# A whole transformer sandwich block (masked 16-head attention, layernorms, picked expert layer) in raw Bass, with a token-based recorder that emits per-engine programs and semaphores

A Trainium2 kernel in raw Bass, reviewed for correctness before it was run.

## The reference

~~~python
import numpy as np
import jax
import jax.numpy as jnp
def _softmax(x, axis=-1):
    return jax.nn.softmax(x, axis=axis)
def _gelu(x):
    return jax.nn.gelu(x, approximate=True)
def _silu(x):
    return jax.nn.silu(x)
def _sigmoid(x):
    return jax.nn.sigmoid(x)
def _layernorm(x, axis=-1, eps=1e-05):
    m = jnp.mean(x, axis=axis, keepdims=True)
    v = jnp.var(x, axis=axis, keepdims=True)
    return (x - m) / jnp.sqrt(v + eps)
def _scatter_add(tgt, idx, src, axis=0):
    return tgt.at[idx].add(src)
def _segment_sum(src, seg, n):
    return jax.ops.segment_sum(src, seg, n)
kernel_name = 'mk_sandwich_d1_jaxref_r2_826f98'
def setup_inputs(seed: int=0):
    np.random.seed(seed)
    _w = jnp.asarray
    def _L0_attn_setup():
        import math
        import jax, jax.numpy as jnp
        import numpy as np
        N_HEAD = 16
        STEP_DIM = 4
        def _make_mask(T):
            m = jnp.tril(jnp.ones((T, T), dtype=jnp.float32))
            cols = jnp.arange(T)
            keep_col = cols % STEP_DIM != STEP_DIM - 1
            return m * keep_col[None, :].astype(jnp.float32)
        key = jax.random.key(seed)
        ks = jax.random.split(key, 9)
        B, T, C = (2, 1024, 512)
        s = 1.0 / math.sqrt(C)
        return {'x': jax.random.normal(ks[0], (B, T, C), dtype=jnp.float32), 'Wq': jax.random.normal(ks[1], (C, C), dtype=jnp.float32) * s, 'bq': jnp.zeros((C,), dtype=jnp.float32), 'Wk': jax.random.normal(ks[2], (C, C), dtype=jnp.float32) * s, 'bk': jnp.zeros((C,), dtype=jnp.float32), 'Wv': jax.random.normal(ks[3], (C, C), dtype=jnp.float32) * s, 'bv': jnp.zeros((C,), dtype=jnp.float32), 'Wp': jax.random.normal(ks[4], (C, C), dtype=jnp.float32) * s, 'bp': jnp.zeros((C,), dtype=jnp.float32)}
    _L0_attn_in = _L0_attn_setup()
    def _L0_ffn_setup():
        import jax, jax.numpy as jnp
        import numpy as np
        NUM_OPS, B, T, D = (8, 8, 256, 512)
        key = jax.random.key(seed)
        k1, k2, k3, k4 = jax.random.split(key, 4)
        x = jax.random.normal(k1, (B, T, D), dtype=jnp.float32)
        W = jax.random.normal(k2, (NUM_OPS, D, D), dtype=jnp.float32) * 0.02
        b = jnp.zeros((NUM_OPS, D), dtype=jnp.float32)
        logits = 0.001 * jax.random.normal(k3, (NUM_OPS,), dtype=jnp.float32)
        u = jax.random.uniform(k4, (NUM_OPS,), dtype=jnp.float32, minval=1e-06, maxval=1.0 - 1e-06)
        return {'x': x, 'W': W, 'b': b, 'logits': logits, 'u': u}
    _L0_ffn_in = _L0_ffn_setup()
    _d = {'L0_attn_x': _L0_attn_in['x'], 'L0_attn_Wq': _L0_attn_in['Wq'], 'L0_attn_bq': _L0_attn_in['bq'], 'L0_attn_Wk': _L0_attn_in['Wk'], 'L0_attn_bk': _L0_attn_in['bk'], 'L0_attn_Wv': _L0_attn_in['Wv'], 'L0_attn_bv': _L0_attn_in['bv'], 'L0_attn_Wp': _L0_attn_in['Wp'], 'L0_attn_bp': _L0_attn_in['bp'], 'L0_ffn_W': _L0_ffn_in['W'], 'L0_ffn_b': _L0_ffn_in['b'], 'L0_ffn_logits': _L0_ffn_in['logits'], 'L0_ffn_u': _L0_ffn_in['u']}
    _x0 = _d['L0_attn_x']
    _d['L0_attn_x'] = jax.random.normal(jax.random.fold_in(jax.random.key(seed), 1), (4, 2048, 512), dtype=_x0.dtype)
    del _x0
    return _d
def reference(L0_attn_x, L0_attn_Wq, L0_attn_bq, L0_attn_Wk, L0_attn_bk, L0_attn_Wv, L0_attn_bv, L0_attn_Wp, L0_attn_bp, L0_ffn_W, L0_ffn_b, L0_ffn_logits, L0_ffn_u):
    def _L0_attn_ref(x, Wq, bq, Wk, bk, Wv, bv, Wp, bp):
        import math
        import jax, jax.numpy as jnp
        import numpy as np
        N_HEAD = 16
        STEP_DIM = 4
        def _make_mask(T):
            m = jnp.tril(jnp.ones((T, T), dtype=jnp.float32))
            cols = jnp.arange(T)
            keep_col = cols % STEP_DIM != STEP_DIM - 1
            return m * keep_col[None, :].astype(jnp.float32)
        B, T, C = x.shape
        H = N_HEAD
        D = C // H
        def heads(y):
            return y.reshape(B, T, H, D).transpose(0, 2, 1, 3)
        q = heads(x @ Wq + bq)
        k = heads(x @ Wk + bk)
        v = heads(x @ Wv + bv)
        att = jnp.einsum('bhtd,bhsd->bhts', q, k) * (1.0 / math.sqrt(D))
        mask = _make_mask(T)
        att = jnp.where(mask[None, None, :, :] == 0, -jnp.inf, att)
        att = jax.nn.softmax(att, axis=-1)
        y = jnp.einsum('bhts,bhsd->bhtd', att, v)
        y = y.transpose(0, 2, 1, 3).reshape(B, T, C)
        return y @ Wp + bp
    def _L0_ffn_ref(x, W, b, logits, u):
        import jax, jax.numpy as jnp
        import numpy as np
        NUM_OPS, B, T, D = (8, 8, 256, 512)
        gumbel = -jnp.log(-jnp.log(u))
        idx = jnp.argmax(jax.nn.log_softmax(logits) + gumbel)
        out = jnp.einsum('btd,de->bte', x, W[idx]) + b[idx]
        return out
    x = L0_attn_x
    x = x + _layernorm(_L0_attn_ref(_layernorm(x, axis=-1), L0_attn_Wq, L0_attn_bq, L0_attn_Wk, L0_attn_bk, L0_attn_Wv, L0_attn_bv, L0_attn_Wp, L0_attn_bp), axis=-1)
    x = x + _layernorm(_L0_ffn_ref(_layernorm(x, axis=-1), L0_ffn_W, L0_ffn_b, L0_ffn_logits, L0_ffn_u), axis=-1)
    return x
_drawn_inputs = setup_inputs
def setup_inputs(seed=0):
    import zlib
    import numpy as np
    out = dict(_drawn_inputs(seed))
    spreads = {'L0_attn_bq': (0.0, 0.1),
     'L0_attn_bk': (0.0, 0.1),
     'L0_attn_bv': (0.0, 0.1),
     'L0_attn_bp': (0.0, 0.1),
     'L0_ffn_b': (0.0, 0.1)}
    factors = {}
    for name, (base, spread) in spreads.items():
        noise = np.random.default_rng([zlib.crc32(name.encode()), seed]).standard_normal(out[name].shape)
        drawn = base * np.exp(spread * noise) if base else spread * noise
        out[name] = jnp.asarray(drawn.astype(out[name].dtype))
    for name, factor in factors.items():
        out[name] = (out[name] * factor).astype(out[name].dtype)
    return out
~~~

## The kernel

A first version; none has passed the check yet.

The kernel computes x + LN(attention(LN(x))) and then x + LN(expert(LN(x))) for four sequences of 2048 tokens, in blocks of 512 tokens. Dense products use fp16 high and low halves with power-of-two scales to reach near-fp32 accuracy. Every fourth key is dropped by compaction, the row maximum is subtracted through two extra contraction rows, and causal masks are added by identity matmuls. A small recorder collects instructions with wait tokens in one sequential trace and plays them back per engine, so that the previous block's output projection and expert layer and the next block's layernorm fill gaps in the attention loop.

~~~python
import concourse.bass as bass
from concourse import mybir
from contextlib import ExitStack
def sandwich_block(nc, x, Wq, bq, Wk, bk, Wv, bv, Wp, bp, Wf, bf, logits, uni, cf, cb, out):
    F32 = mybir.dt.float32
    F16 = mybir.dt.float16
    BF16 = mybir.dt.bfloat16
    I32 = mybir.dt.int32
    U32 = mybir.dt.uint32
    ALU = mybir.AluOpType
    ACT = mybir.ActivationFunctionType
    AX = mybir.AxisListType
    RMAX = bass.bass_isa.ReduceOp.max
    NB, T, C = x.shape
    H, D = 16, 32
    NJ = T // 512
    NU = NB * NJ
    MW = 176
    T0 = (0, 168, 336)
    EPS = 1e-5
    XS = 256.0
    SM = float(2.0 ** 15)
    ctx = ExitStack()
    with ctx:
        def sb(name, shape, dt):
            return ctx.enter_context(nc.sbuf_tensor(name, shape, dt))
        WH = sb("WH", [128, 5, 4, 512], F16)
        WL = sb("WL", [128, 5, 4, 512], F16)
        KST = sb("KST", [128, H, 384 * NJ], F16)
        QST = sb("QST", [128, H, 512], F16)
        V = sb("V", [128, 3 * NJ, 512], F32)
        XB = sb("XB", [128, 4, 512], F32)
        XTH = sb("XTH", [128, 4, 512], F16)
        XTL = sb("XTL", [128, 4, 512], F16)
        XCH = sb("XCH", [128, 4, 384], F16)
        XCL = sb("XCL", [128, 4, 384], F16)
        QKH = sb("QKH", [128, 2, 512], F16)
        QKL = sb("QKL", [128, 2, 512], F16)
        SC = sb("SC", [128, 4, 512], F32)
        P = sb("P", [128, 2, 4, 512], F32)
        OTH = sb("OTH", [128, 4, 512], F16)
        OTL = sb("OTL", [128, 4, 512], F16)
        YX = sb("YX", [128, 4, 512], F32)
        XR = sb("XR", [128, 2, 512], F32)
        Z = sb("Z", [128, 4, 512], F32)
        BPB = sb("BPB", [128, 512], F32)
        BFB = sb("BFB", [128, 512], F32)
        IDF = sb("IDF", [128, 128], F32)
        CB = sb("CB", [128, 128 + 96 + 3 * MW], BF16)
        ONES = sb("ONES", [128, 32], F32)
        MP = sb("MP", [128, NJ, 4, 4, 4], F32)
        MX = sb("MX", [128, 2, 4, 4], F32)
        MROW = sb("MROW", [4, 2, 2, 512], F16)
        M32 = sb("M32", [4, 2, 512], F32)
        STA = sb("STA", [128, 4, 4, 6], F32)
        MV = sb("MV", [128, 4, 4, 2], F32)
        RR = sb("RR", [128, 4, 4, 4], F32)
        NHALF = sb("NHALF", [128, 4], F32)
        BIA = sb("BIA", [128, 3, 4], F32)
        BIS = sb("BIS", [128, 3, 4], F32)
        WM = sb("WM", [128, 8], F32)
        WMA = sb("WMA", [128, 8], F32)
        PW = sb("PW", [128, 8], F32)
        BD = sb("BD", [128, 3], F32)
        SW = sb("SW", [128, 8], F32)
        SS = sb("SS", [128, 3], F32)
        CO = sb("CO", [128, 8], F32)
        EX = sb("EX", [128, 2], F32)
        G8 = sb("G8", [1, 10, 8], F32)
        GI = sb("GI", [1, 8], U32)
        IDB = CB[:, 0:128]
        MASKM = CB[:, 128:224]
        MASKT = [CB[:, 224 + MW * i:224 + MW * (i + 1)] for i in range(3)]
        psS = ctx.enter_context(nc.psum_tensor("psS", [128, 4, 512], F32))
        psO = ctx.enter_context(nc.psum_tensor("psO", [128, 512], F32))
        psU = ctx.enter_context(nc.psum_tensor("psU", [128, 512], F32))
        psG = ctx.enter_context(nc.psum_tensor("psG", [128, 2, 512], F32))
        sems, counts = {}, {}
        prog = {"pe": [], "act": [], "dve": [], "gp": [], "sp": []}
        def put(eng, fn, waits=(), sig=None):
            tok = None
            if sig:
                if sig not in sems:
                    sems[sig] = ctx.enter_context(nc.semaphore(sig))
                    counts[sig] = 0
                counts[sig] += 16 if eng == "sp" else 1
                tok = (sig, counts[sig])
            prog[eng].append((tuple(w for w in waits if w), fn, sig))
            return tok
        def play(eng, e):
            seen = {}
            for waits, fn, sig in prog[eng]:
                for s, v in waits:
                    if seen.get(s, 0) < v:
                        e.wait_ge(sems[s], v)
                        seen[s] = v
                i = fn(e)
                if sig:
                    i.then_inc(sems[sig], 16 if eng == "sp" else 1)
        def dma(o, i, waits=(), sig=None):
            return put("sp", lambda e: e.dma_start(o, i), waits, sig)
        def act(o, i, f, waits, sig, bias=0.0, scale=1.0):
            return put("act", lambda e: e.activation(o, i, f, bias=bias, scale=scale), waits, sig)
        def ts(eng, o, i, s1, s2, op0, op1, waits, sig):
            return put(eng, lambda e: e.tensor_scalar(o, i, s1, s2, op0, op1), waits, sig)
        def tt(eng, o, a, b, op, waits, sig):
            return put(eng, lambda e: e.tensor_tensor(o, a, b, op), waits, sig)
        def stt(o, a, s, b, op0, op1, waits, sig):
            return put("dve", lambda e: e.scalar_tensor_tensor(out=o, in0=a, scalar=s, in1=b, op0=op0, op1=op1),
                       waits, sig)
        def mm(o, l, r, start, stop, waits=(), sig=None):
            return put("pe", lambda e: e.matmul(o, l, r, start=start, stop=stop), waits, sig)
        def tr(o, i, ident, waits=(), sig=None):
            return put("pe", lambda e: e.transpose(o, i, ident), waits, sig)
        gfree = [[], []]
        gat = [0]
        def gslot():
            k = gat[0] % 2
            gat[0] += 1
            return k, gfree[k]
        scfree = [[], [], [], []]
        scat = [0]
        def scslot():
            k = scat[0] % 4
            scat[0] += 1
            return k, scfree[k]
        consts = []
        consts.append(dma(IDF[:, :], cf, sig="d_cf"))
        consts.append(dma(CB[:, :], cb, sig="d_cb"))
        stage = [P[:, 0, :, :], P[:, 1, :, :], YX[:, :, :], Z[:, :, :], XB[:, :, :]]
        g8 = lambda k: G8[0:1, k, :]
        dl = dma(g8(0), logits[None, :], sig="d_lg")
        du = dma(g8(1), uni[None, :], sig="d_lu")
        dW = [dma(stage[n], w.rearrange("(k p) n -> p k n", p=128), sig=f"d_w{n}")
              for n, w in enumerate((Wq, Wk, Wv, Wp))]
        for n, b in enumerate((bq, bk, bv)):
            db = put("sp", lambda e, n=n, b=b: e.dma_start(BIA[:, n, :], b.rearrange("(k p) -> p k", p=128),
                                                           allow_slow_non_contiguous=True), (), "d_b")
        dbp = dma(BPB[:, :], bp[None, :].broadcast_to([128, 512]), sig="d_bp")
        t = act(g8(2), g8(1), ACT.Ln, [du], "a_p")
        tln = act(g8(2), g8(2), ACT.Ln, [t], "a_p", scale=-1.0)
        t = put("dve", lambda e: e.max(g8(3), g8(0)), [dl], "v_p")
        t = ts("dve", g8(4), g8(0), G8[0:1, 3, 0:1], None, ALU.subtract, ALU.bypass, [t], "v_p")
        t = put("act", lambda e: e.activation(g8(5), g8(4), ACT.Exp, accum_out=G8[0:1, 6, 0:1]), [t], "a_p")
        t = act(G8[0:1, 6, 1:2], G8[0:1, 6, 0:1], ACT.Ln, [t], "a_p")
        t = ts("dve", g8(7), g8(4), G8[0:1, 6, 1:2], None, ALU.subtract, ALU.bypass, [t], "v_p")
        t = tt("dve", g8(7), g8(7), g8(2), ALU.subtract, [t, tln], "v_p")
        t = put("dve", lambda e: e.max(g8(8), g8(7)), [t], "v_p")
        t = put("dve", lambda e: e.max_index(GI[0:1, :], g8(8), g8(7)), [t], "v_p")
        pick = {}
        def load_expert(e):
            i = e.value_load(GI[0:1, 0:1], min_val=0, max_val=7)
            return e.dma_start(stage[4], Wf[bass.ds(i, 1), :, :].rearrange("a (k p) n -> p (a k) n", p=128))
        def load_expert_bias(e):
            i = e.value_load(GI[0:1, 0:1], min_val=0, max_val=7)
            return e.dma_start(BFB[:, :], bf[bass.ds(i, 1), :].broadcast_to([128, 512]))
        dW.append(put("sp", load_expert, [t], "d_w4"))
        dbf = put("sp", load_expert_bias, [t], "d_bf")
        put("dve", lambda e: e.memset(ONES[:, :], 1.0), (), "v_c")
        put("dve", lambda e: e.memset(NHALF[:, :], -0.5), (), "v_c")
        put("dve", lambda e: e.memset(WM[:, :], 0.0), (), "v_c")
        put("dve", lambda e: e.memset(MP[:, :, :, :, :], -3.0e38), (), "v_c")
        put("dve", lambda e: e.memset(QST[96:128, :, :], 0.0), (), "v_c")
        t = put("dve", lambda e: e.memset(KST[96:128, :, :], 0.0), (), "v_c")
        ready = put("dve", lambda e: e.memset(KST[96:98, :, :], SM), [t], "v_c")
        for n in range(5):
            t = put("dve", lambda e, n=n: e.tensor_reduce(WM[:, n:n + 1], stage[n].rearrange("p k n -> p (k n)"),
                                                          AX.X, ALU.max, apply_absolute_value=True),
                    [dW[n], ready], "v_p")
        for n in range(3):
            t = put("dve", lambda e, n=n: e.tensor_reduce(WM[:, 5 + n:6 + n], BIA[:, n, :], AX.X, ALU.max,
                                                          apply_absolute_value=True), [db, ready], "v_p")
        t = put("gp", lambda e: e.partition_all_reduce(WMA[:, :], WM[:, :], 128, RMAX), [t], "g_c")
        t = ts("dve", WMA[:, :], WMA[:, :], 1e-18, None, ALU.max, ALU.bypass, [t], "v_p")
        def pow2(o, i, waits):
            return ts("dve", o.bitcast(I32), i.bitcast(I32), 0x7F800000, None, ALU.bitwise_and, ALU.bypass,
                      waits, "v_p")
        t = pow2(PW[:, 0:5], WMA[:, 0:5], [t])
        t1 = put("dve", lambda e: e.reciprocal(SW[:, 0:5], PW[:, 0:5]), [t], "v_p")
        tsw = ts("dve", SW[:, 0:5], SW[:, 0:5], 2.0 ** 14, None, ALU.mult, ALU.bypass, [t1], "v_p")
        t = stt(BD[:, :], WMA[:, 0:3], float(C), WMA[:, 5:8], ALU.mult, ALU.add, [t], "v_p")
        t = pow2(BD[:, :], BD[:, :], [t])
        t = put("dve", lambda e: e.reciprocal(SS[:, :], BD[:, :]), [t], "v_p")
        t0 = ts("dve", SS[:, 0:2], SS[:, 0:2], 2.0 ** 11, None, ALU.mult, ALU.bypass, [t], "v_p")
        t = ts("dve", SS[:, 2:3], SS[:, 2:3], 2.0 ** 14, None, ALU.mult, ALU.bypass, [t0], "v_p")
        t = ts("dve", CO[:, 0:5], PW[:, 0:5], 2.0 ** -14, None, ALU.mult, ALU.bypass, [t], "v_p")
        t = ts("dve", CO[:, 5:8], CO[:, 0:3], 1.0 / XS, None, ALU.mult, ALU.bypass, [t], "v_p")
        t = tt("dve", CO[:, 0:2], CO[:, 5:7], SS[:, 0:2], ALU.mult, [t], "v_p")
        t = ts("dve", CO[:, 2:3], CO[:, 7:8], 1.0, None, ALU.mult, ALU.bypass, [t], "v_p")
        t = ts("dve", CO[:, 4:5], CO[:, 4:5], 1.0 / XS, None, ALU.mult, ALU.bypass, [t], "v_p")
        t = put("dve", lambda e: e.reciprocal(EX[:, 0:1], SS[:, 2:3]), [t], "v_p")
        t = tt("dve", CO[:, 3:4], CO[:, 3:4], EX[:, 0:1], ALU.mult, [t], "v_p")
        for n in range(3):
            t = ts("dve", BIS[:, n, :], BIA[:, n, :], SS[:, n:n + 1], None, ALU.mult, ALU.bypass, [t], "v_p")
        t = tt("dve", EX[:, 0:1], SS[:, 0:1], SS[:, 1:2], ALU.mult, [t], "v_p")
        t = put("dve", lambda e: e.reciprocal(EX[:, 1:2], EX[:, 0:1]), [t], "v_p")
        tsc = ts("dve", EX[:, 1:2], EX[:, 1:2], float(D) ** -0.5, None, ALU.mult, ALU.bypass, [t], "v_p")
        wtok = []
        for n in range(5):
            w1 = act(WH[:, n, :, :], stage[n], ACT.Copy, [tsw], "a_w", scale=SW[:, n:n + 1])
            wtok.append(stt(WL[:, n, :, :].rearrange("p k n -> p (k n)"), stage[n].rearrange("p k n -> p (k n)"),
                            SW[:, n:n + 1], WH[:, n, :, :].rearrange("p k n -> p (k n)"),
                            ALU.mult, ALU.subtract, [w1], "v_w"))
        wall = wtok[-1]
        pe_ready = [("d_cf", 16), ("d_cb", 16), ready, wall, tsc]
        class St:
            pass
        st = St()
        st.xb_free = [wall]
        st.xt_free = []
        st.xc_free = []
        st.xc_ready = None
        st.xt_ready = None
        st.qk_free = [[], []]
        st.qk_at = 0
        st.qst_free = [[None] for _ in range(4)]
        st.kst_free = [None]
        st.v_free = [None]
        st.q_in = {}
        st.k_in = {}
        st.v_in = {}
        st.m_in = {}
        st.p_free = [[wall], [wall]]
        st.s_free = [None, None]
        st.o_free = []
        st.ot_free = []
        st.yx_free = [wall]
        st.z_free = [wall]
        st.xr_free = [[], []]
        st.mrow_free = [[], []]
        st.mx_free = [None, None]
        st.ot = {}
        st.pair = 0
        st.step = 0
        st.pend = None
        st.mcount = 0
        st.ln = 0
        def factors(k, src, scale, toks):
            ta = None
            for r in range(4):
                ta = put("dve", lambda e, r=r: e.bn_aggr(MV[:, k, r, :], STA[:, k, r, :]), toks, "v_ln")
            tb = ts("dve", RR[:, k, 0, :], MV[:, k, :, 1], EPS, None, ALU.add, ALU.bypass, [ta], "v_ln")
            tc = tt("gp", RR[:, k, 1, :], RR[:, k, 0, :], NHALF[:, :], ALU.pow, [tb], "g_ln")
            td = ts("dve", RR[:, k, 2, :], RR[:, k, 1, :], scale, None, ALU.mult, ALU.bypass, [tc], "v_ln")
            return stt(RR[:, k, 3, :], MV[:, k, :, 0], -1.0, RR[:, k, 2, :], ALU.mult, ALU.mult, [td], "v_ln")
        def stats(k, r, src, waits):
            return put("dve", lambda e: e.bn_stats(STA[:, k, r, :], src), waits, "v_ln")
        def normed(k, r, o, i, waits, sig="g_n"):
            return ts("gp", o, i, RR[:, k, 2, r:r + 1], RR[:, k, 3, r:r + 1], ALU.mult, ALU.add, waits, sig)
        def transposed(src_toks):
            tl = None
            for kt in range(4):
                k, fr = gslot()
                tp = None
                for r in range(4):
                    tp = tr(psG[:, k, 128 * r:128 * r + 128], XB[:, r, 128 * kt:128 * kt + 128], IDF[:, :],
                            pe_ready[0:2] + [src_toks[r]] + fr, "p_g")
                th = act(XTH[:, kt, :], psG[:, k, :], ACT.Copy, [tp] + st.xt_free, "a_g")
                tl = tt("dve", XTL[:, kt, :], psG[:, k, :], XTH[:, kt, :], ALU.subtract, [th], "v_g")
                gfree[k] = [tl]
                st.xb_free = [tp]
                yield
            st.xt_ready = tl
        def ln1(u):
            b, j = divmod(u, NJ)
            td = dma(XB[:, :, :], x[b, 512 * j:512 * j + 512, :].rearrange("(r p) c -> p r c", p=128),
                     st.xb_free, "d_x")
            for r in range(4):
                t = stats(0, r, XB[:, r, :], [td])
            yield
            f = factors(0, None, XS, [t])
            n = [normed(0, r, XB[:, r, :], XB[:, r, :], [f]) for r in range(4)]
            yield
            yield
            for _ in transposed(n):
                yield
            v4 = lambda a: a[:, :, :].rearrange("p k (g f) -> p (k g) f", f=4)[:, :, 0:3]
            v3 = lambda a: a[:, :, :].rearrange("p k (g f) -> p (k g) f", f=3)
            for o, i in ((XCH, XTH), (XCL, XTL)):
                st.xc_ready = ts("gp", v3(o), v4(i), 1.0, 0.0, ALU.mult, ALU.add, [st.xt_ready] + st.xc_free, "g_x")
            yield
        def proj3(o, lh, ll, rh, rl, waits):
            tp = None
            n = 0
            for kt in range(4):
                for l, r in ((lh, rh), (ll, rh), (lh, rl)):
                    tp = mm(o, l(kt), r(kt), n == 0, n == 11, waits if n == 0 else (), "p_g" if n == 11 else None)
                    n += 1
            return tp
        def project_qk(u, mt, which):
            j = u % NJ
            n = 384 if which else 512
            k, fr = gslot()
            c = slice(128 * mt, 128 * mt + 128)
            rh, rl = ((XCH, XCL) if which else (XTH, XTL))
            tp = proj3(psG[:, k, 0:n], lambda kt: WH[:, which, kt, c], lambda kt: WL[:, which, kt, c],
                       lambda kt: rh[:, kt, :], lambda kt: rl[:, kt, :],
                       pe_ready + fr + [st.xc_ready, st.xt_ready])
            if which:
                st.xc_free = [tp]
            else:
                st.xt_free = [tp]
            s, sfr = scslot()
            i = st.qk_at % 2
            st.qk_at += 1
            ta = act(SC[:, s, 0:n], psG[:, k, 0:n], ACT.Identity, [tp] + sfr, "a_g",
                     bias=BIS[:, which, mt:mt + 1], scale=CO[:, which:which + 1])
            gfree[k] = [ta]
            tg = ts("gp", QKH[:, i, 0:n], SC[:, s, 0:n], 1.0, 0.0, ALU.mult, ALU.add, [ta] + st.qk_free[i], "g_q")
            tv = tt("dve", QKL[:, i, 0:n], SC[:, s, 0:n], QKH[:, i, 0:n], ALU.subtract, [tg], "v_q")
            scfree[s] = [tv]
            w = st.kst_free if which else st.qst_free[mt]
            rows = ((QKH, 0), (QKL, 32), (QKH, 64)) if which else ((QKH, 0), (QKH, 32), (QKL, 64))
            td = None
            for src, p0 in rows:
                for a in range(4):
                    dst = (KST[p0:p0 + 32, 4 * mt + a, 384 * j:384 * j + 384] if which
                           else QST[p0:p0 + 32, 4 * mt + a, :])
                    td = dma(dst, src[32 * a:32 * a + 32, i, 0:n], [tv] + w, f"d_{'qk'[which]}{mt}")
            st.qk_free[i] = [td]
            (st.k_in if which else st.q_in)[mt] = td
        def project_v(u):
            j = u % NJ
            for a in range(3):
                k, fr = gslot()
                c = slice(128 * a, 128 * a + 128)
                tp = proj3(psG[:, k, :], lambda kt: XCH[:, kt, c], lambda kt: XCL[:, kt, c],
                           lambda kt: WH[:, 2, kt, :], lambda kt: WL[:, 2, kt, :],
                           pe_ready + fr + [st.xc_ready])
                st.xc_free = [tp]
                tv = act(V[:, 3 * j + a, :], psG[:, k, :], ACT.Copy, [tp] + st.v_free, "a_v", scale=CO[:, 2:3])
                gfree[k] = [tv]
                st.v_in[u] = tv
                yield
        def chunks(w):
            out_, at = [], 0
            while w - at > 512:
                n = min(512, w - at - 96)
                out_.append((at, n))
                at += n
            out_.append((at, w - at))
            return out_
        def maxima(u, g):
            j = u % NJ
            tv = None
            first = [st.q_in[g], st.k_in[g]] + pe_ready
            for r in range(4):
                for a in range(4):
                    h = 4 * g + a
                    cs = chunks(384 * j + 96 * (r + 1))
                    for ci, (c0, n) in enumerate(cs):
                        k, fr = gslot()
                        last = ci == len(cs) - 1
                        tp = mm(psG[:, k, 0:n], QST[0:96, h, 128 * r:128 * r + 128], KST[0:96, h, c0:c0 + n],
                                True, not last, first + fr, None if last else "p_g")
                        if last:
                            tp = mm(psG[:, k, n - 96:n], IDB, MASKM, False, True, (), "p_g")
                        tv = put("dve", lambda e, k=k, n=n, r=r, a=a, ci=ci: e.tensor_reduce(
                            MP[:, j, r, a, ci:ci + 1], psG[:, k, 0:n], AX.X, ALU.max), [tp, ready], "v_m")
                        gfree[k] = [tv]
                        yield
            i = st.mcount % 2
            st.mcount += 1
            tm = put("dve", lambda e: e.tensor_reduce(
                MX[:, i, :, :].rearrange("p r a -> p (r a)"), MP[:, j, :, :, :].rearrange("p r a c -> p (r a) c"),
                AX.X, ALU.max), [tv, st.mx_free[i]], "v_m")
            yield
            k, fr = gslot()
            for r in range(4):
                tp = tr(psG[0:4, k, 128 * r:128 * r + 128], MX[:, i, r, :], IDF[:, :], [tm] + fr, "p_g")
            st.mx_free[i] = tp
            ta = act(M32[:, i, :], psG[0:4, k, :], ACT.Copy, [tp] + st.mrow_free[i], "a_m", scale=-1.0 / SM)
            gfree[k] = [ta]
            tg = put("gp", lambda e: e.tensor_scalar(MROW[:, i, 0, :], M32[:, i, :], 1.0, 0.0, ALU.mult, ALU.add),
                     [ta], "g_m")
            tv = tt("dve", MROW[:, i, 1, :], M32[:, i, :], MROW[:, i, 0, :], ALU.subtract, [tg], "v_m")
            td = None
            for a in range(4):
                for l in range(2):
                    td = dma(QST[96 + l:97 + l, 4 * g + a, :], MROW[a:a + 1, i, l, :],
                             [tv, ready] + st.qst_free[g], f"d_m{g}")
            st.mrow_free[i] = [td]
            st.m_in[g] = td
            yield
        def pv(item):
            u, g, sb_, t0, buf, first, last, toks = item
            tp = None
            for which in range(2):
                for a in range(4):
                    h = 4 * g + a
                    ps = psU if which else psO
                    l = ONES[:, :] if which else V[:, sb_, 32 * h:32 * h + 32]
                    w = list(toks) + [st.v_in[u]] + (st.o_free if first else [])
                    tp = mm(ps[32 * a:32 * a + 32, t0:512], l, P[:, buf, a, t0:512], first, last, w,
                            "p_pv" if which and a == 3 else None)
            st.p_free[buf] = [tp]
            if last:
                evacuate(u, g, tp)
        def evacuate(u, g, tp):
            s1, f1 = scslot()
            s2, f2 = scslot()
            t1 = act(SC[:, s1, :], psU[:, :], ACT.Copy, [tp] + f1, "a_o")
            t2 = act(SC[:, s2, :], psO[:, :], ACT.Copy, f2, "a_o", scale=SS[:, 2:3])
            st.o_free = [t2]
            t = put("dve", lambda e: e.reciprocal(SC[:, s1, :], SC[:, s1, :]), [t1], "v_o")
            t = tt("dve", SC[:, s2, :], SC[:, s2, :], SC[:, s1, :], ALU.mult, [t, t2], "v_o")
            scfree[s1] = [t]
            tg = ts("gp", OTH[:, g, :], SC[:, s2, :], BIS[:, 2, g:g + 1], 1.0, ALU.add, ALU.mult,
                    [t] + st.ot_free, "g_o")
            t = stt(OTL[:, g, :], SC[:, s2, :], BIS[:, 2, g:g + 1], OTH[:, g, :], ALU.add, ALU.subtract, [tg], "v_o")
            scfree[s2] = [t]
            st.ot[u] = t
        def attend(u, g, fill):
            j = u % NJ
            nsb = 3 * j + 3
            for sb_ in range(nsb):
                dg = sb_ - 3 * j
                t0 = T0[dg] if dg >= 0 else 0
                buf = st.step % 2
                st.step += 1
                toks = []
                for p in range(2):
                    k = st.pair % 2
                    st.pair += 1
                    tp = None
                    for q in range(2):
                        h = 4 * g + 2 * p + q
                        tp = mm(psS[:, 2 * k + q, t0:512], KST[:, h, 128 * sb_:128 * sb_ + 128], QST[:, h, t0:512],
                                True, dg < 0, [st.q_in[g], st.k_in[g], st.m_in[g], st.s_free[k]],
                                "p_qk" if dg < 0 and q else None)
                        if dg >= 0:
                            tp = mm(psS[:, 2 * k + q, t0:t0 + MW], IDB, MASKT[dg], False, True, (),
                                    "p_qk" if q else None)
                    te = act(P[:, buf, 2 * p:2 * p + 2, t0:512], psS[:, 2 * k:2 * k + 2, t0:512], ACT.Exp,
                             [tp] + st.p_free[buf], "a_e", scale=EX[:, 1:2])
                    st.s_free[k] = te
                    toks.append(te)
                    lastqk = tp
                if st.pend:
                    pv(st.pend)
                st.pend = (u, g, sb_, t0, buf, sb_ == 0, sb_ == nsb - 1, toks)
                fill()
            st.qst_free[g] = [lastqk]
        def flush():
            if st.pend:
                pv(st.pend)
                st.pend = None
        def finish(u):
            b, j = divmod(u, NJ)
            xrow = lambda r: x[b, 512 * j + 128 * r:512 * j + 128 * r + 128, :]
            orow = lambda r: out[b, 512 * j + 128 * r:512 * j + 128 * r + 128, :]
            xr = [None] * 4
            for r in range(2):
                xr[r] = dma(XR[:, r, :], xrow(r), st.xr_free[r], f"d_r{r}")
            tq = None
            for r in range(4):
                k, fr = gslot()
                c = slice(128 * r, 128 * r + 128)
                tp = proj3(psG[:, k, :], lambda kt: OTH[:, kt, c], lambda kt: OTL[:, kt, c],
                           lambda kt: WH[:, 3, kt, :], lambda kt: WL[:, 3, kt, :], fr + [st.ot[u]])
                st.ot_free = [tp]
                tv = stt(YX[:, r, :], psG[:, k, :], CO[:, 3:4], BPB[:, :], ALU.mult, ALU.add,
                         [tp, dbp] + st.yx_free, "v_g")
                gfree[k] = [tv]
                tq = stats(1, r, YX[:, r, :], [tv])
                yield
            f = factors(1, None, 1.0, [tq])
            for r in range(4):
                t = normed(1, r, YX[:, r, :], YX[:, r, :], [f])
                t = tt("dve", YX[:, r, :], YX[:, r, :], XR[:, r % 2, :], ALU.add, [t, xr[r]], "v_r")
                st.xr_free[r % 2] = [t]
                if r < 2:
                    xr[r + 2] = dma(XR[:, r, :], xrow(r + 2), [t], f"d_r{r}")
                tq = stats(2, r, YX[:, r, :], [t])
            yield
            f = factors(2, None, XS, [tq])
            n = [normed(2, r, XB[:, r, :], YX[:, r, :], [f] + st.xb_free) for r in range(4)]
            yield
            yield
            for _ in transposed(n):
                yield
            for r in range(4):
                k, fr = gslot()
                c = slice(128 * r, 128 * r + 128)
                tp = proj3(psG[:, k, :], lambda kt: XTH[:, kt, c], lambda kt: XTL[:, kt, c],
                           lambda kt: WH[:, 4, kt, :], lambda kt: WL[:, 4, kt, :], fr + [st.xt_ready])
                st.xt_free = [tp]
                tv = stt(Z[:, r, :], psG[:, k, :], CO[:, 4:5], BFB[:, :], ALU.mult, ALU.add,
                         [tp, dbf] + st.z_free, "v_g")
                gfree[k] = [tv]
                tq = stats(3, r, Z[:, r, :], [tv])
                yield
            f = factors(3, None, 1.0, [tq])
            td = None
            for r in range(4):
                t = normed(3, r, Z[:, r, :], Z[:, r, :], [f])
                t = tt("dve", Z[:, r, :], Z[:, r, :], YX[:, r, :], ALU.add, [t], "v_r")
                td = dma(orow(r), Z[:, r, :], [t], "d_out")
            st.yx_free = [t]
            st.z_free = [td]
            yield
        def drain(it):
            for _ in it:
                pass
        def chain(*its):
            for it in its:
                for _ in it:
                    yield
        def project(u):
            for mt in range(1, 4):
                project_qk(u, mt, 1)
                yield
                project_qk(u, mt, 0)
                yield
        def start(u):
            project_qk(u, 0, 1)
            project_qk(u, 0, 0)
            rest = chain(project_v(u), project(u))
            next(rest)
            next(rest)
            m = maxima(u, 0)
            n = 0
            for _ in m:
                n += 1
                if n % 3 == 0:
                    next(rest, None)
            drain(rest)
        drain(ln1(0))
        start(0)
        for u in range(NU):
            j = u % NJ
            nsb = 3 * j + 3
            slow = finish(u - 1) if u else iter(())
            if u + 1 < NU:
                slow = chain(slow, ln1(u + 1))
            nslow = (22 if u else 0) + 9
            total = 4 * nsb
            done = [0, 0]
            for g in range(4):
                fast = maxima(u, g + 1) if g < 3 else iter(())
                nfast = 2 + sum(len(chunks(384 * j + 96 * (r + 1))) for r in range(4)) * 4
                fdone = [0]
                def fill():
                    done[0] += 1
                    fdone[0] += 1
                    i = fdone[0]
                    for _ in range(nfast * i // nsb - nfast * (i - 1) // nsb):
                        next(fast, None)
                    i = done[0]
                    for _ in range(nslow * i // total - nslow * (i - 1) // total):
                        next(slow, None)
                attend(u, g, fill)
                drain(fast)
            drain(slow)
            flush()
            st.v_free = [("p_pv", counts["p_pv"])]
            st.kst_free = [("p_qk", counts["p_qk"])]
            if u + 1 < NU:
                start(u + 1)
        drain(finish(NU - 1))
        last = [(s, counts[s]) for s in counts if s.startswith("d_")]
        block = ctx.enter_context(nc.Block())
        @block.sync
        def _(e):
            play("sp", e)
            for s, v in last:
                e.wait_ge(sems[s], v)
        @block.gpsimd
        def _(e):
            play("gp", e)
        @block.scalar
        def _(e):
            play("act", e)
        @block.vector
        def _(e):
            play("dve", e)
        @block.tensor
        def _(e):
            play("pe", e)
_INS = ['L0_attn_x', 'L0_attn_Wq', 'L0_attn_bq', 'L0_attn_Wk', 'L0_attn_bk', 'L0_attn_Wv', 'L0_attn_bv',
        'L0_attn_Wp', 'L0_attn_bp', 'L0_ffn_W', 'L0_ffn_b', 'L0_ffn_logits', 'L0_ffn_u']
def kernel(**inputs):
    import numpy as _np
    import ml_dtypes as _ml
    import concourse.bacc as _bacc
    from concourse import mybir as _mybir
    from concourse.bass_utils import run_bass_kernel_spmd as _run
    nc = _bacc.Bacc("TRN2", target_bir_lowering=False, num_devices=1, dynamic_dma_scratch_size=1024)
    arrays, args = {}, []
    def give(name, a):
        arrays[f"in_{name}_dram"] = a
        args.append(nc.dram_tensor(f"in_{name}_dram", a.shape, _mybir.dt.from_np(a.dtype), kind="ExternalInput").ap())
    for name in _INS:
        give(name, _np.ascontiguousarray(inputs[name]))
    BIG = -1.0e38
    cb = _np.zeros((128, 128 + 96 + 3 * 176), _np.float32)
    cb[:, 0:128] = _np.eye(128)
    key = _np.arange(384)
    tok = 4 * (key // 3) + key % 3
    cb[:, 128:224] = _np.where(tok[None, 0:96] > _np.arange(128)[:, None], BIG, 0.0)
    for i, t0 in enumerate((0, 168, 336)):
        cb[:, 224 + 176 * i:224 + 176 * (i + 1)] = _np.where(
            tok[128 * i:128 * i + 128, None] > t0 + _np.arange(176)[None, :], BIG, 0.0)
    give("cf", _np.eye(128, dtype=_np.float32))
    give("cb", cb.astype(_ml.bfloat16))
    shape = inputs['L0_attn_x'].shape
    args.append(nc.dram_tensor("out_0_dram", shape, _mybir.dt.float32, kind="ExternalOutput").ap())
    sandwich_block(nc, *args)
    r = _run(nc, [arrays], core_ids=[0])
    return r.results[0]["out_0_dram"]
~~~

## The check

The check is the build for the chip, then a run in the instruction-level simulator with its race detector on. The run must end, and the outputs must be finite and agree with the reference within bounds. The ways it can end:

A. it passes
B. a data race: two accesses to the same memory (SBUF, PSUM or DRAM) that nothing orders, a PSUM bank conflict among them
C. a semaphore race: a wait that different increments can meet, or an increment or clear that is not ordered with a wait and can change what the wait sees
D. deadlock or hang: instructions wait on each other for ever, whether the build finds the cycle, the simulator stops, or the run times out
E. NaN or inf turns up in an output or on the way
F. wrong values: finite, but they differ from the reference by more than the check allows
G. a read of memory that was never written or still holds another tile's data, or an access out of bounds
H. the build refuses the kernel: no space, an operand or instruction that the hardware rules do not allow, or a check of the builder such as low-precision accumulation
I. the chip stops the program with an error

## The review, before the run

**Deadlock.** `put` returns a token only for work already recorded, and `play` keeps record order on every engine. The record is therefore a topological order of all waits. No cycle is possible, including through `st.pend` and the interleaved generators.

**psG slots.** Every user calls `gslot()` and sets `gfree[k]` with no `yield` between, so interleaving `fast` and `slow` cannot hand out a live bank. In `transposed`, ACT reads first and DVE waits `[th]`; `gfree[k] = [tl]` covers both. Safe.

**psS and P.** Pair `k` waits `st.s_free[k]`, the Exp two pairs back. Exp of step s waits the PV of step s-2 through `st.p_free[buf]`. psO and psU are freed by `t2`, which follows `t1` on ACT. Each start matmul on psO or psU covers its own quadrant and all 512 columns, since `sb_ == 0` always has `t0 = 0`. Per the Trainium skill (PSUM page), a start clears only the quadrants written, so the four heads do not disturb each other. PSUM use is 4+1+1+2 = 8 banks.

**OTH/OTL reuse.** `evacuate(u, 0)` runs in the first step of g=1, before that step's `fill`. By then `slow` has taken 31·nsb//(4·nsb) = 7 steps. `finish(u-1)` needs four to record its Wp matmuls, so `st.ot_free` is already their last token. Safe, with three to spare.

**XB, XTH, XCH.** The GpSimd compaction reads XTH. The next ACT write waits `st.xt_free`, whose Q matmul waited `st.xc_ready`. `finish` and `ln1` are chained, so they never share XB or XTH at once.

**KST, QST, V.** `kst_free` and `v_free` take the last `p_qk` and `p_pv`. The maxima matmuls precede that `p_qk` on PE. Rows 96–127 are zeroed, and rows 96–97 of KST hold 2^15, before `ready`.

**Semaphores.** DMA tokens are batch totals (12 for q or k, 8 for m, 4 for out). The next batch on each semaphore is issued only after a wait on the previous total. `d_r0` and `d_r1` have one transfer in flight. About 54 semaphores are used.

**Same-engine hazards.** Prologue DVE steps chain through `t`; `bn_stats` signals `v_ln`, `bn_aggr` waits on it, and the factors wait on `v_ln` and `g_ln`. MP rewrites follow the transposes that waited `tm`.

**Indices.** `chunks` always leaves a last piece of at least 96 columns and at most three pieces, and MP has four. Diagonal blocks hold tokens 0–169, 170–340 and 341–510, inside windows 0–176, 168–344 and 336–512. Skipped columns are fully masked. Bias column g matches channels 128g+32a+d.

**Numerics.** Scaled weights stay below 2^15, q and k below 2^12, values below 2^15, all within fp16. The mask of -1e38 stays finite, and after the Exp scale it gives 0. An error in the shift cancels between numerator and denominator. CO, SS and EX scales undo each other.

**Space.** The tensors sum to about 227,950 bytes per partition, or 228,064 with 32-byte padding. The Trainium skill (SBUF page) gives 224 KiB active; less the 1,024-byte scratch this is 228,352. It fits by under 300 bytes, so another hidden reservation larger than that or coarser padding would break it.

**Least trusted.** The build is the weakest place: the SBUF margin, and `ps[32 * a:32 * a + 32, t0:512]`, where a=3 puts an fp32 matmul output at partition 96 with no explicit tile position. The Trainium skill (TensorE page) allows 96 as a column start. Less certain builder forms are the integer immediate in `pow2`, GpSimd `ALU.pow`, and a per-partition scale on `ACT.Copy`. A float-converted immediate in `pow2` would wreck every scale.

Chances: A 57%, B 7%, C 2%, D 3%, E 4%, F 8%, G 2%, H 16%, I 1%.

Forecast: A

## The result

The version passed the check.

## Why

Nothing but the pass is shown: there is no earlier try and no run with a part left out. The accounts below rest on the code, and every slip named is not run.

**Waits.** `put` hands out a token only for work already recorded, and `play` keeps each engine's work in record order. Every wait therefore points backwards in one sequence, which excludes a cycle. A token taken for work not yet recorded would have lost that guarantee.

**psG.** Two slots serve projections, maxima, transposes and both output products. Each user takes `gslot()` and sets `gfree[k]` before its next `yield`, so the interleaved generators cannot take over a live slot. In `transposed`, DVE waits `[th]`, so ACT and DVE never read the bank at once, and `gfree[k] = [tl]` covers both. Freeing on `th` would have let PE overwrite the bank under the DVE subtraction.

**OTH and OTL.** `evacuate(u, 0)` is recorded in the first step of g=1, before that step's `fill`. By then `slow` has advanced 31·nsb // (4·nsb) = 7 times, and `finish(u-1)` records its four Wp products in its first four. `st.ot_free` therefore already names the last of them. With `nslow` at 12, only three would have been recorded, and nothing would have ordered the rewrite of OTH after the fourth product's read.

**XTH.** GpSimd compacts it and PE then projects from it. The Q projections wait `st.xc_ready`, so the next ACT write, which waits `st.xt_free`, also follows the compaction. Without that entry in `project_qk`, `st.xt_free` would cover the GpSimd read through the same wait in `project_v`, which PE meets before the last Q projection, but the K projections of group 0 would read XCH and XCL with no wait on the compaction.

**DMA counts.** One head group's q or k takes 12 transfers on one semaphore, and `td` carries the total after the twelfth. The next batch follows a wait on that total, so only a full count is ever used.

**Masks.** Kept keys in the three diagonal blocks are tokens 0–169, 170–340 and 341–510. The windows are columns 0–175, 168–343 and 336–511. Columns left of a window are earlier than every key in the block, and columns right of it are later than every key. With `MW` at 168 the last window would end at 503, and query 504 would see token 505.

**Numbers.** Rows 0–95 of QST and KST hold the pairs high·high, high·low and low·high. Rows 96–97 subtract the row maximum. Key 0 is kept and visible to every query, so no row is wholly masked. The same `P` feeds numerator and denominator, so a rounding error in the shift cancels. The -1e38 mask stays finite, and after the Exp it gives 0.

**Build.** The tensors sum to 227,952 bytes per partition. The Trainium skill (SBUF page) gives 224 KiB active, and the code passes `dynamic_dma_scratch_size=1024`, which, taken as bytes per partition, leaves 228,352. The pass shows that the builder found room. It also accepted the fp32 products written at partition 96, GpSimd `ALU.pow`, and the per-partition scale on `ACT.Copy`.

**Not settled.** The size of the numerical error, the padding actually applied and the number of spare bytes are not shown.

## On a chip

The pass leaves open how the chip's own Exp and Ln tables affect the error: the Trainium skill (ScalarE activation page) measures Exp off by up to 165 ULP, and nothing shown says whether the simulator models that. Timing, and GpSimd `ALU.pow` on silicon, were not run.

## The review in hindsight

The forecast was right. The deciding step was to treat the record as "a topological order of all waits" and then to count the places where that order alone proves nothing: the seven advances of `slow` against the four Wp products, the twelve-transfer totals, and the window bounds. The byte sum was also worked out in numbers, and it agrees with a recount.

One doubt was left open that could have been narrowed by reading. The review feared "A float-converted immediate in `pow2`". The Trainium skill (DVE scalar operands page) says an immediate in bit-vector mode is a raw 32-bit pattern, and the operands there are bitcast to `I32`. How the builder encodes the Python integer is not stated there, so that part of the doubt was fair. The hardware side of the doubt about partition 96 was answered by the review's own citation, which allows it as a column start; whether the builder would take it without an explicit tile position was not.

The numerics line gave ranges but no error estimate. The product left out of `proj3` is low times low. With 11-bit fp16 halves that is about 2^-22 of the product, which would have supported the forecast.

## What to carry to other kernels

Where interleaved generators share buffers and read their free tokens at record time, count how far each generator has advanced when the token is read, because a token read too early names the wrong last user. Where several DMAs share a semaphore, check that every wait uses the full batch total and that the next batch starts only after it. For masked diagonal blocks of compacted keys, list the first and last original token of each block and compare them with both ends of the window.
